# A change to a kernel

A Trainium2 kernel in Tile for eight cores. Each change is traced through the code before it is run; then its result is given, and at the end why.

## The inputs

From the reference program:

~~~python
kernel_name = 'mk_flamingo_gated_d2_seqx_r8_b66513'
~~~

The reference program's inputs, by name, type and shape, before any split over the cores:

~~~text
x: bfloat16 [4, 256, 512]
ctx_4096: bfloat16 [4, 64, 512]
g_xattn: bfloat16 [2]
g_ffn: bfloat16 [2]
L0_xattn_Wq: bfloat16 [512, 4096]
L0_xattn_bq: bfloat16 [4096]
L0_xattn_Wkv: bfloat16 [512, 2048]
L0_xattn_bkv: bfloat16 [2048]
L0_xattn_Wo: bfloat16 [4096, 512]
L0_xattn_bo: bfloat16 [512]
L0_ffn_w_gate_up: bfloat16 [2752, 512]
L0_ffn_w_down: bfloat16 [512, 1376]
L1_xattn_Wq: bfloat16 [512, 4096]
L1_xattn_Wk: bfloat16 [512, 1024]
L1_xattn_Wv: bfloat16 [512, 1024]
L1_xattn_Wo: bfloat16 [4096, 512]
L1_xattn_q_norm_w: bfloat16 [128]
L1_xattn_k_norm_w: bfloat16 [128]
L1_ffn_base_W: bfloat16 [512, 512]
L1_ffn_gate_W: bfloat16 [28, 512]
L1_ffn_lora_A: bfloat16 [28, 8, 512]
L1_ffn_lora_B: bfloat16 [28, 512, 8]
~~~

## The kernel

This version passes the check below. Parts that the changes do not touch are left out, as marked.

~~~python
import math
from contextlib import ExitStack
from concourse import bass, mybir
from concourse.libnrt import (
    PhysicalAddress,
    get_dma_mask_from_physical,
    logical_to_physical_core_id,
)
from concourse.masks import make_identity
F32 = mybir.dt.float32
BF = mybir.dt.bfloat16
AF = mybir.ActivationFunctionType
OP = mybir.AluOpType
AX = mybir.AxisListType
PAIRS = ("core_a", "core_b")
# ... lines 16 to 53 stand in the diff
        "x": (PAIRS, None, None),
        "ctx_4096": (PAIRS, None, None),
        "L0_xattn_Wq": (None, "hbm"),
        "L0_xattn_bq": ("hbm",),
        "L0_xattn_Wo": ("hbm", None),
        "L1_xattn_Wq": (None, "hbm"),
        "L1_xattn_Wk": (None, "hbm"),
        "L1_xattn_Wv": (None, "hbm"),
        "L1_xattn_Wo": ("hbm", None),
    }
def _target(arm, rank):
    chip = arm.logical - arm.logical % 8
    dst = logical_to_physical_core_id(
        (chip + rank) % 128, arm.node_id_4, trn_type="TRN2"
    )
    mask = get_dma_mask_from_physical(arm.pa.phys, dst)
    return PhysicalAddress.from_phys(dst), mask
def kernel(tc, ins, outs):
    nc = tc.nc
    out = outs[0][:]
    ins = {k: v[:] for k, v in ins.items()}
    pid = nc.partition_id()
    par = pid % 2
    POOL = mybir.EngineType.Pool
    ET = mybir.EngineType
    with ExitStack() as es:
        cp = es.enter_context(tc.tile_pool(name="const", bufs=1))
        wp = es.enter_context(tc.tile_pool(name="wts", bufs=1))
        ap = es.enter_context(tc.tile_pool(name="acts", bufs=1))
        tp = es.enter_context(tc.tile_pool(name="tmp", bufs=3))
        pa = es.enter_context(
            tc.tile_pool(name="pa", bufs=1, space=bass.MemoryType.PSUM)
        )
        ps2 = es.enter_context(tc.tile_pool(name="ps2", bufs=1, space=bass.MemoryType.PSUM))
        es.enter_context(tc.manual_schedule(engines={ET.PE, ET.Activation, ET.DVE, ET.Pool, ET.SP}))
# ... lines 89 to 92 left out
        def bank(which, shape, dt=F32):
            if which >= 4:
                return pair(which - 4, 512 if dt is F32 else 1024, dt)[:, 0, 0:shape[1]]
            return pa.tile(shape, dt, tag=f"b{which}", name=f"ps_b{which}")
        def pst(n=1024, which=None, dt=BF):
            if which is None:
                which = turn["t"]
                turn["t"] ^= 1
            return bank(which + 2, [128, n], dt)
        def acc(which=None):
            if which is None:
                which = turn["a"]
                turn["a"] ^= 1
            return bank(which, [128, 512])
        def copy(eng, dst, src):
            return eng.copy(dst, src) if eng is act else eng.tensor_copy(dst, src)
# ... lines 109 to 163 left out
        gwT = wp.tile([128, 4, 28], BF, name="gwT")
# ... lines 165 to 168 left out
        ident = cp.tile([128, 128], BF, name="ident")
        make_identity(nc, ident[:])
# ... lines 171 to 191 left out
        recv_b = ap.tile([128, 512], BF, name="recv_b")
        recv_f = [ap.tile([128, 8, 256], BF, name=f"recv_f{j}") for j in range(2)]
        for j in range(2):
            pool.memset(recv_f[j][:], 0.0)
        vz = ap.tile([128, 2, 512], BF, name="vz")
        pool.memset(vz[:], 0.0)
        wk1 = wp.tile([128, 4, 512], BF, tag="wC", name="wk1")
        wv1 = wp.tile([128, 4, 512], BF, tag="wD", name="wv1")
        wq1 = wp.tile([128, 4, 2048], BF, tag="wB", name="wq1")
        wo1 = wp.tile([128, 16, 512], BF, tag="wA", name="wo1")
        lbn = wp.tile([112, 128, 8], BF, name="lbn")
        lbp = wp.tile([112, 8, 128], BF, name="lbp")
        lb = wp.tile([112, 2, 512], BF, name="lb")
        def transpose4(dst, src, eng=dve):
            p = pst(512)
            for k in range(4):
                pe.transpose(p[:, k * 128:(k + 1) * 128], src[:, k * 128:(k + 1) * 128], ident[:])
            copy(eng, dst, p[:].rearrange("p (k t) -> p k t", k=4))
        ctxT = ap.tile([128, 4, 64], BF, name="ctxT")
        xT = ap.tile([128, 4, 2, 128], BF, tag="xv", name="xT")
        bT = cp.tile([128, 32], F32, name="bT")
        te = cp.tile([128, 4], F32, name="te")
        tg = cp.tile([128, 4], F32, name="tg")
        xb = ap.tile([128, 512], F32, name="xb")
        kT0 = ap.tile([128, 4, 64], BF, name="kT0")
        vT0 = ap.tile([128, 4, 64], BF, name="vT0")
        qT0 = ap.tile([128, 16, 2, 128], BF, tag="q", name="qT0")
        vw = ap.tile([128, 8, 512], BF, tag="vo", name="vw")
# ... lines 220 to 226 stand in the diff
            shared_outs=[recv_a[:], xs[1][:], recv_b[:], recv_f[0][:], recv_f[1][:], wgA[:], wuA[:], wdA[:], wbA[:]],
            sems=10,
        ) as cc:
            def send_partner(dst, src, slot):
                for arm in tc.SwitchCoreId([POOL]):
                    pa_, mask = _target(arm, (arm.logical % 8) ^ 1)
                    cc.remote_dma(dst, src, remote_sem=cc.sems[slot], pid=pa_.pnc, routing_id=pa_.rid, dma_engine_mask=mask)
            def recv(dst, slot):
                cc.wait_inc(cc.sems[slot], 16, acquire=[dst])
            D = {}
            def small(key, w, bufs=3):
                D[key] = t = tp.tile([128, w], F32, tag=key.rstrip("0123456789"), name=key, bufs=bufs)
                return t
            def ss(eng, o, i, a, b=None, op0=OP.mult, op1=OP.add):
                eng.tensor_scalar(o, i, a, b, op0, *(() if b is None else (op1,)))
            def t4(key, b, src, n=128):
                D[key] = p = bank(b, [128, 4 * n], BF)
                for k in range(4):
                    pe.transpose(p[:, k * n:(k + 1) * n], src[0:n, k * 128:(k + 1) * 128], ident[0:n, 0:n])
            wz = ap.tile([128, 512], BF, name="wz")
            dve.memset(wz[:], 0.0)
            D["warm"] = pair(1)[:, 0, :]
            def warm(m):
                for _ in range(m):
                    pe.matmul(D["warm"][:], wz[:, 0:128], wz[:], start=True, stop=True)
            warm(8)
            xr = {0: x_own, 1: x_oth}
            def ln_steps(pre, src):
                def b_(w):
                    D[pre, "st", w] = t = tp.tile([128, 6], F32, tag="bst", name="st")
                    dve.bn_stats(t[:], src(w)[:])
                def a_(w):
                    D[pre, "mv", w] = t = tp.tile([128, 2], F32, tag="bmv", name="mv")
                    dve.bn_aggr(t[:], D[pre, "st", w][:])
                def l_(w):
                    D[pre, "rs", w] = t = tp.tile([128, 1], F32, tag="brs", name="rs")
                    act.activation(t[:], D[pre, "mv", w][:, 1:2], AF.Ln, bias=eps5[:])
                def e_(w):
                    r = D[pre, "rs", w][:]
                    act.activation(r, r, AF.Exp, scale=-0.5)
                def x_(w):
                    D[pre, "xl", w] = t = tp.tile([128, 512], BF, tag="h", name="xl")
                    dve.tensor_scalar(t[:], src(w)[:], D[pre, "mv", w][:, 0:1], D[pre, "rs", w][:], OP.subtract, OP.mult)
                return b_, a_, l_, e_, x_
            lnz, lny = ln_steps("z", lambda w: xr[w]), ln_steps("y", lambda w: x2)
# ... lines 272 to 281 left out
            def ZT(e, b, w):
                if w == 2:
                    t4(("zt", w), b, ctx, 64)
                    warm(3)
                else:
                    t4(("zt", w), b, D["z", "xl", w])
            def ZC(e, b, w):
                copy(e, ctxT[:] if w == 2 else xT[:, :, w, :], D["zt", w][:].rearrange("p (k t) -> p k t", k=4))
            def ZR(e, b):
                D["zr"] = p = bank(b, [128, 1024], BF)
                pe.transpose(p[:, 0:32], rows[:], ident[0:32, 0:32])
            def ZRE(e, b):
                dve.tensor_copy(bT[:], D["zr"][:, 0:32])
            def ZTA(e, b):
                act.activation(te[:], gates[:], AF.Exp, scale=-2.0)
            def ZTD(e, b):
                dve.tensor_scalar(te[:], te[:], 1e30, 1.0, OP.min, OP.add)
                dve.reciprocal(te[:], te[:])
                dve.tensor_scalar(tg[:], te[:], 2.0, -1.0, OP.mult, OP.add)
            def ZXA(e, b):
                pool.tensor_scalar(xb[:], bo[:], tg[:, 0:1], None, OP.mult)
            def ZXB(e, b):
                pool.tensor_tensor(xb[:], xb[:], x_own[:], OP.add)
            def ZK(e, b, i):
                D["zk", i] = p = bank(b, [128, 512])
# ... lines 307 to 311 left out
            def ZKE(e, b, i):
                bcol = 16 + 4 * i
                dve.tensor_tensor(
                    (kT0, vT0)[i][:], D["zk", i][:, 0:256].rearrange("p (h t) -> p h t", h=4),
                    bT[:, bcol:bcol + 4].unsqueeze(2).broadcast_to([128, 4, 64]), OP.add)
            def ZQ(e, b, t):
                D["zq", t] = p = bank(b, [128, 512])
# ... lines 319 to 323 left out
            def ZQE(e, b, t):
                for j in range(2):
                    h = 2 * t + j
                    src = D["zq", t][:, j * 256:(j + 1) * 256].rearrange("p (b t) -> p b t", b=2)
                    if e is act:
                        act.activation(qT0[:, h, :, :], src, AF.Identity, bias=bT[:, h:h + 1])
                    else:
                        ss(dve, qT0[:, h, :, :], src, bT[:, h:h + 1], op0=OP.add)
            def ZS(e, b, i):
                D["zs", i] = p = bank(b, [128, 512])
# ... lines 334 to 338 left out
            def ZM(e, b, i):
                dve.tensor_reduce(small(f"zmx{i}", 8, 4)[:], z3(i), AX.X, OP.max)
            def ZU(e, b, i):
                D["zu", i] = t = tp.tile([128, 8, 64], F32, tag="f", name="sb0")
                dve.tensor_tensor(t[:], z3(i), D[f"zmx{i}"][:].unsqueeze(2).broadcast_to([128, 8, 64]), OP.subtract)
            def ZP(e, b, i):
                D["ze", i] = t = tp.tile([128, 8, 64], BF, tag="qsq", name="e0", bufs=5)
                act.activation(t[:], D["zu", i][:], AF.Exp, scale=ISQ)
            def ZSM(e, b, i):
                dve.tensor_reduce(small(f"zsm{i}", 8, 4)[:], D["ze", i][:], AX.X, OP.add)
            def ZRC(e, b, i):
                dve.reciprocal(small(f"zrc{i}", 8, 4)[:], D[f"zsm{i}"][:])
            def ZN(e, b, i):
                D["zp", i] = t = tp.tile([128, 8, 64], BF, tag="pn0", name="pn0", bufs=4)
                e.tensor_tensor(t[:], D["ze", i][:], D[f"zrc{i}"][:].unsqueeze(2).broadcast_to([128, 8, 64]), OP.mult)
            def ZNT(e, b, i):
                t4(("zn", i), b, D["zp", i][:].rearrange("p h t -> p (h t)"))
            def ZNE(e, b, i):
                copy(e, pT0[:, i // 2, i % 2 * 4:i % 2 * 4 + 4, :], D["zn", i][:].rearrange("p (k t) -> p k t", k=4))
            def ZW(e, b, j):
                D["zw", j] = p = bank(b, [128, 512])
                for i in range(2):
                    pe.matmul(p[i * 64:(i + 1) * 64, :], vT0[:, j // 2, :], wo0[:, 2 * j + i, :], start=True, stop=True)
            def ZWE(e, b, j):
                copy(e, vw[:, j, :], D["zw", j][:])
            def ZO(e, b, i):
                blk, j = divmod(i, 10)
                if j == 0:
                    D["zo", blk] = bank(b, [128, 512])
# ... lines 368 to 372 left out
            def ZSC(e, b):
                copy(e, snd_a[:], D["zo", 1][:])
            def ZSD(e, b):
                send_partner(recv_a[:], snd_a[:], 0)
            def ZRV(e, b):
                recv(recv_a[:], 0)
            def ZRI(e, b):
                pe.matmul(D["zo", 0][:], ident[:], recv_a[:], start=False, stop=True)
            def last64(q, i):
                return slice((2 * q + i) * 172 + 108, (2 * q + i) * 172 + 172)
            def FT(e, b, w):
                D["ft", w] = p = bank(b, [128, 1024], BF)
                if w == 2:
                    for r in range(8):
                        pe.transpose(p[:, r * 64:(r + 1) * 64], wdn[:, r * 172:r * 172 + 128], ident[0:64, 0:64])
                    for q in range(4):
                        for i in range(2):
                            pe.transpose(p[i * 64:(i + 1) * 64, 512 + q * 64:576 + q * 64], wdn[:, last64(q, i)], ident[0:64, 0:64])
                    return
                for x, m in ((0, 128), (1, 44)):
                    for k in range(4):
                        o = k * 172 + x * 128
                        pe.transpose(p[:, o:o + m], (wg, wu)[w][0:m, x, k * 128:(k + 1) * 128], ident[0:m, 0:m])
            def FE(e, b, w):
                p = D["ft", w]
                if w == 2:
                    copy(e, wdS[:, 0:8, :].rearrange("p c d -> p (c d)"), p[:, 0:512])
                    ss(dve, wdS[:, 8:12, :].rearrange("p c d -> p (c d)"), p[:, 512:768], fresh[:])
                else:
                    copy(e, (wgS, wuS)[w][:].rearrange("p k j -> p (k j)"), p[:, 0:688])
            sent = ((wgA, wgS, 4), (wuA, wuS, 5), (wdA, wdS, 6), (wbA, wbS, 9))
            def FS(e, b, w):
                dst, src, slot = sent[w]
                cc.remote_dma_broadcast_einops(dst[:], src[:].rearrange("p a b -> p (a b)"), remote_sem=cc.sems[slot],
                                               repeat="R p f -> S p R f")
            def FR(e, b, w):
                recv(sent[w][0][:], sent[w][2])
# ... lines 410 to 416 stand in the diff
                    for k in range(4):
                        pe.transpose(p[:, o + k * m:o + (k + 1) * m], src[:, k * 128:(k + 1) * 128], ident[0:m, 0:m])
            def WE(e, b):
                p = D["wt"]
                copy(e, wbS[:, :, 0:64], p[:, 0:256].rearrange("p (k n) -> p k n", k=4))
                copy(e, wbS[:, :, 64:92], p[:, 256:368].rearrange("p (k n) -> p k n", k=4))
                copy(e, gwT[:].rearrange("p k n -> p (k n)"), p[:, 368:480])
            def load_after(last, out, in_):
                w_ = ld(out=out, in_=in_)
                tc.add_manual_dep(w_.ins, last.ins.name,
                                  mybir.DependencyInfo(mybir.DependencyClass.Sync, mybir.DependencyReason.DATA),
                                  reason="transfers between cores go first")
            def load_kv1(last, w, m):
                for k in range(4):
                    load_after(last, w[:, k, :], kin(ins[m])[:, k, :])
            def load_l1(last):
                for q in range(4):
                    load_after(last, lbn[q * 28:(q + 1) * 28, :, :], ins["L1_ffn_lora_B"][:, q * 128:(q + 1) * 128, :])
                wq1_d = kin(ins["L1_xattn_Wq"])
                for c in range(4):
                    for k in range(4):
                        ld(out=wq1[:, k, c * 512:(c + 1) * 512], in_=wq1_d[:, k, c * 512:(c + 1) * 512])
                wo1_d = kin(ins["L1_xattn_Wo"])
                for c in range(16):
                    ld(out=wo1[:, c, :], in_=wo1_d[:, c, :])
            def LB(e, b):
                pool.tensor_copy(lbp[:], lbn[:].rearrange("e o r -> e r o"))
                for i in range(2):
                    for q in range(4):
                        ld(out=lb[:, i, q * 128:(q + 1) * 128], in_=lbp[q * 28 + i * 14:q * 28 + i * 14 + 14, :, :])
            def X2(e, b):
                load_l1(dve.scalar_tensor_tensor(x2[:], D["zo", 0][:], tg[:, 0:1], xb[:], OP.mult, OP.add))
            def YB(e, b):
                lny[0](0)
            def YA(e, b):
                lny[1](0)
            def YL(e, b):
# ... lines 454 to 478 stand in the diff
                g_mm(i, wgA, p[:, 0, :])
            def GU(e, b, i):
                g_mm(i, wuA, D["g", i][:, 1, :])
            def GS(e, b, i):
                D["sg", i] = sg = tp.tile([128, 512], F32, tag="f", name="sg")
                act.activation(sg[:], D["g", i][:, 0, :], AF.Silu)
            def GM(e, b, i):
                dve.tensor_tensor(hT[:, i * 4:i * 4 + 4, :].rearrange("p c t -> p (c t)"), D["sg", i][:], D["g", i][:, 1, :], OP.mult)
            def YD(e, b, c):
                if c == 0:
                    D["py"] = bank(b, [128, 512])
                pe.matmul(D["py"][:], hT[:, c, :], wdA[:].rearrange("p r (c d) -> p r c d", c=12)[:, :, c, :], start=c == 0, stop=c == 11)
            x3T, recv_x = [t[:, 0:256].bitcast(BF).rearrange("p (k t) -> p k t", k=4) for t in xs]
            ns = [t[:, 256:260] for t in xs]
            srcs = {0: x3T, 1: recv_x, 2: ctxT}
            x3b = ap.tile([128, 512], F32, name="x3b")
            wqk = cp.tile([128, 1], F32, name="wqk")
            b2s = cp.tile([128, 2], F32, name="b2s")
            kT1 = ap.tile([128, 4, 384], BF, tag="pk", name="kT1")
            v1 = ap.tile([128, 2, 512], BF, tag="xv", name="v1")
            qT1 = ap.tile([128, 2, 16, 128], BF, tag="q", name="qT1")
            rq = ap.tile([128, 2, 16], F32, name="rq")
            oT1 = ap.tile([128, 2, 16, 128], BF, tag="vo", name="oT1")
            snd_b = ap.tile([128, 512], BF, tag="snd", name="snd_b")
            units = [(blk, g, jj) for blk in (1, 0) for g in range(4) for jj in range(2)]
            n = len(units)
            def X3(e, b):
# ... lines 506 to 514 stand in the diff
            def LV(e, b):
                act.activation(small("lv3", 1)[:], D["sv3"][:], AF.Ln, bias=eps5[:], scale=1.0 / 512)
            def NS0(e, b):
                act.activation(ns[0][:, 0:1], D["lv3"][:], AF.Exp, scale=-0.5)
            def NS1(e, b):
                act.activation(ns[0][:, 1:2], D["lv3"][:], AF.Exp, bias=l128[:], scale=-1.0)
            def NS2(e, b):
                ss(dve, ns[0][:, 2:3], D["lv3"][:], -0.5)
            def NS3(e, b):
                ss(dve, ns[0][:, 3:4], D["lv3"][:], -0.5, lisq[:])
            def BB(e, b):
                D["b2"] = p = bank(b, [128, 1024], BF)
                pe.transpose(p[:, 0:32], rows2[:], ident[0:32, 0:32])
# ... lines 528 to 539 stand in the diff
                recv(xs[1][:], 1)
            def kv(w, which, b, weight):
                if w == 2:
                    p = bank(b, [128, 512])
                    D["k", w], D["v", w] = p[0:64, :], p[64:128, :]
                    for k in range(4):
                        for wt, o in ((wk1, "k"), (wv1, "v")):
                            pe.matmul(D[o, w], ctxT[:, k, :], wt[:, k, :], start=k == 0, stop=k == 3)
                    return
                if w == 1:
                    D[which, w] = bank(b, [128, 512])[:]
                elif which == "k":
                    p = pair(b)
                    D["k", w], D["v", w] = p[:, 0, :], p[:, 1, :]
                for k in range(4):
                    pe.matmul(D[which, w], srcs[w][:, k, :], weight[:, k, :], start=k == 0, stop=k == 3)
            def PK(e, b, w):
                kv(w, "k", b, wk1)
            def PV(e, b, w):
                kv(w, "v", b, wv1)
            def rows_of(w):
                return 64 if w == 2 else 128
            def KSQ(e, b, w):
                D["ksq", w] = t = tp.tile([128, 512], F32, tag="f", name="ksq")
                act.activation(t[0:rows_of(w), :], D["k", w], AF.Square)
            def VC(e, b, w):
                pv = D["v", w]
                if w == 2:
                    act.copy(vz[0:64, 0, :], pv)
                    act.copy(vz[64:128, 1, :], pv)
                else:
                    act.activation(v1[:, w, :], pv, AF.Copy, scale=ns[w][:, 0:1])
            def KSS(e, b, w):
                m = rows_of(w)
                dve.tensor_reduce(small(f"kss{w}", 4)[0:m, :], D["ksq", w][0:m, :].rearrange("p (h d) -> p h d", h=4), AX.X, OP.add)
            def RKL(e, b, w):
                m = rows_of(w)
                act.activation(small(f"rk{w}", 4)[0:m, :], D[f"kss{w}"][0:m, :], AF.Ln, bias=eps6[0:m, :], scale=1.0 / 128 if w == 2 else ns[w][:, 1:2])
            def RKE(e, b, w):
                r = D[f"rk{w}"][0:rows_of(w), :]
                act.activation(r, r, AF.Exp, scale=-0.5, **({} if w == 2 else {"bias": ns[w][:, 2:3]}))
            def KN(e, b, w):
                D["kn", w] = kn = tp.tile([128, 512], BF, tag="h", name="kn")
                m = rows_of(w)
                dve.tensor_tensor(kn[0:m, :].rearrange("p (h d) -> p h d", h=4), D["k", w].rearrange("p (h d) -> p h d", h=4),
                                  D[f"rk{w}"][0:m, :].unsqueeze(2).broadcast_to([m, 4, 128]), OP.mult)
            def KT(e, b, w):
                t4(("kt", w), b, D["kn", w], rows_of(w))
            def KE(e, b, w):
                p3 = D["kt", w][:].rearrange("p (h t) -> p h t", h=4)
                if w == 2:
                    ss(dve, kT1[:, :, 0:64], p3, wqk[:])
                    ss(dve, kT1[:, :, 320:384], p3, wqk[:])
                else:
                    ss(dve, kT1[:, :, 64 + w * 128:192 + w * 128], p3, wqk[:])
# ... lines 595 to 601 left out
            def QA(e, b, i):
                D["q", i] = bank(b, [128, 512])
                q_mm(i, 0)
            def QB(e, b, i):
# ... lines 606 to 608 left out
            def QE(e, b, i):
                copy(e, q_dst(i), D["q", i][:])
            def QS(e, b, i):
                D["qs", i] = sq = tp.tile([128, 512], BF, tag="qsq", name="qsq", bufs=5)
                if e is act:
                    act.activation(sq[:], D["q", i][:], AF.Square)
                else:
                    pool.tensor_tensor(sq[:], q_dst(i), q_dst(i), OP.mult)
# ... lines 617 to 619 left out
            def RM(e, b, i):
                blk, g0, g1 = rq_groups(i)
                D["rm", i] = p = bank(b, [128, 512])
# ... lines 623 to 626 left out
            def RL(e, b, i):
                blk, g0, g1 = rq_groups(i)
                act.activation(rq[:, blk, g0 * 4:g1 * 4], D["rm", i][:, 0:(g1 - g0) * 4], AF.Ln, bias=eps6[:], scale=ns[blk][:, 1:2])
            def RE(e, b, i):
                blk, g0, g1 = rq_groups(i)
                r = rq[:, blk, g0 * 4:g1 * 4]
                act.activation(r, r, AF.Exp, bias=ns[blk][:, 3:4], scale=-0.5)
            def A(e, b, u):
# ... lines 635 to 639 left out
            def M(e, b, u):
                dve.tensor_reduce(small(f"m2{u}", 2, 4)[:], D["s", u][:, :, 0:320], AX.X, OP.max)
# ... lines 642 to 644 left out
            def NB(e, b, u):
                dve.scalar_tensor_tensor(small(f"nb{u}", 2, 4)[:], D[f"m2{u}"][:], -1.0, rq_u(u), OP.mult, OP.mult)
            def E(e, b, u):
                D["pr", u] = pr = tp.tile([128, 2, 320], BF, tag="pr", name="pr", bufs=5)
                sm = small(f"sm{u}", 2, 5)
                for i in range(2):
                    act.activation(pr[:, i, :], D["s", u][:, i, 0:320], AF.Exp, bias=D[f"nb{u}"][:, i:i + 1],
                                   scale=rq_u(u)[:, i:i + 1], accum_out=sm[:, i:i + 1])
            def RC(e, b, u):
                dve.reciprocal(small(f"rc{u}", 2, 5)[:], D[f"sm{u}"][:])
            def N0(e, b, u, i=0):
                pr = D["pr", u]
                ss(e, pr[:, i, :], pr[:, i, :], D[f"rc{u}"][:, i:i + 1])
            def N1(e, b, u):
                N0(e, b, u, 1)
            def B(e, b, u):
                pr = D["pr", u][:].rearrange("p i k -> p (i k)")
                D["t", u] = p = bank(b, [128, 640], BF)
                for dcol, scol in ((0, 0), (128, 384), (256, 128), (384, 512), (512, 256)):
                    pe.transpose(p[:, dcol:dcol + 128], pr[:, scol:scol + 128], ident[:])
            def PT(e, b, u):
                D["pt", u] = pT = tp.tile([128, 640], BF, tag="pT", name="pT", bufs=4)
                dve.tensor_copy(pT[:], D["t", u][:])
            def C(e, b, u):
                blk, g, jj = units[u]
                if b is not None:
                    D["po", blk, g] = bank(b, [128, 512])
                o = D["po", blk, g][:, jj * 256:(jj + 1) * 256]
                pT, gs = D["pt", u], slice(g * 128, (g + 1) * 128)
# ... lines 674 to 679 left out
            def OV(e, b, u):
                blk, g, jj = units[u]
                h0, nh, c = (g * 4, 4, 0) if u < n - 2 else (g * 4 + jj * 2, 2, jj * 256)
                copy(e, oT1[:, blk, h0:h0 + nh, :].rearrange("p h t -> p (h t)"), D["poc", u][:, c:c + nh * 128])
            def D_(e, b, u):
                blk, g, jj = units[u]
                if b is not None:
                    D["o", blk] = bank(b, [128, 512])
                for h in range(g * 4 + jj * 2, g * 4 + jj * 2 + 2):
                    pe.matmul(D["o", blk][:], oT1[:, blk, h, :], wo1[:, h, :], start=h == 0, stop=h == 15)
            def SB(e, b):
                copy(e, snd_b[:], D["o", 1][:])
                send_partner(recv_b[:], snd_b[:], 2)
            def RB(e, b):
                recv(recv_b[:], 2)
            def XB(e, b):
                ss(pool, x3b[:], recv_b[:], tg[:, 1:2])
                pool.tensor_tensor(x3b[:], x3b[:], x3[:], OP.add)
            steps = {f.__name__.rstrip("_"): f for f in (
                ZB, ZA, ZL, ZE, ZX, ZT, ZC, ZR, ZRE, ZTA, ZTD, ZXA, ZXB, ZK, ZKE, ZQ, ZQE, ZS, ZM, ZU, ZP, ZSM, ZRC, ZN, ZNT, ZNE,
                ZW, ZWE, ZO, ZSC, ZSD, ZRV, ZRI, FT, FE, FS, FR, WM, WT, WE, LB, YB, YA, YL, YE, YX, TLS, TLE, YT, YC, GG, GU, GS, GM, YD,
                X3, NMU, XC, SQV, LV, BB, BBS, XT, XE, SEND, RECV, PK, PV, KSQ, VC, KSS, RKL, RKE, KN, KT, KE,
                QA, QB, QE, QS, RM, RL, RE, A, M, NB, E, RC, N0, N1, B, PT, C, OV, D_, SB, RB, XB)}
            steps.update(NS0=NS0, NS1=NS1, NS2=NS2, NS3=NS3, X3=X3, X2=X2)
            x3 = ap.tile([128, 512], F32, name="x3")
            engines = {"A": act, "D": dve, "P": pool, "T": pe, "-": None}
            for entry in SCHEDULE.split():
                f, arg, eng, b = entry.split(":")
                steps[f](engines[eng], int(b) if b else None, *([int(arg)] if arg else []))
            q0 = D["o", 0]
            def warm4(n, b):
                p = acc(b)
                for _ in range(n):
                    pe.matmul(p[:], ident[:], wo1[:, 0, :], start=True, stop=True)
            x4 = ap.tile([128, 512], F32, tag="r24", name="x4")
# ... lines 715 to 724 stand in the diff
            rs4 = tp.tile([128, 1], F32, tag="rs4", name="rs4")
# ... lines 726 to 754 stand in the diff
            hlT = tp.tile([112, 2, 128], BF, tag="hlT", name="hlT")
            warm4(2, 1)
# ... lines 757 to 777 stand in the diff
                    for j in range(2):
                        nc.sync.dma_start(out=of[:, 0, cols[j]], in_=y[j][:])
                    for j in range(2):
                        cc.wait_inc(cc.sems[(3, 7)[j]], 7 * 8, acquire=[recv_f[j][:]])
                        nc.sync.dma_start(out=of[:, 1:8, cols[j]], in_=recv_f[j][:, 1:8, :])
                else:
                    pa_, mask = _target(arm, 0)
                    engs = [e for e in range(16) if mask >> e & 1][:8]
                    for j in range(2):
                        cc.remote_dma(recv_f[j][:, me, :], y[j][:], remote_sem=cc.sems[(3, 7)[j]], local_sem=cc.sems[8], pid=pa_.pnc,
                                      routing_id=pa_.rid, dma_engine_mask=sum(1 << e for e in engs))
                    cc.wait_inc(cc.sems[8], 16, acquire_for_writing=[y[0][:], y[1][:]], block_collective=True)
~~~

## The check

Each version is built for the chip and then run in the instruction-level simulator with its race detector on. The run must end, and the outputs must be finite and agree with the reference within bounds. A version can fail by a data race, a semaphore race, a deadlock, NaN or inf, wrong values, a read of memory that it has not written, or a refusal by the build. The simulator fills memory that was never written with NaN and refuses most reads of bytes that still belong to an earlier tile. Tile gives a tile its slot at its first write; tiles of one tag take their slots in the order in which the code first writes them, while other ready work may be reordered; a deadlock over slots is found when the kernel is built.

## Change 1, to the kernel above

~~~diff
--- before.py
+++ after.py
@@ -16,38 +16,39 @@
 ISQ = 128.0 ** -0.5
 SCHEDULE = """
 ZB:0:D: ZB:1:D: ZT:2:T:3 ZA:0:D: ZA:1:D: ZL:0:A: ZL:1:A: ZE:0:A: ZE:1:A: ZX:0:D: ZX:1:D: ZT:0:T:2 ZC:2:A: ZT:1:T:1
-ZC:0:A: ZR::T:3 ZC:1:D: ZRE::D: ZQ:0:T:1 ZQ:2:T:3 ZQE:0:A: ZQ:1:T:2 ZQE:2:A: ZTA::A: ZK:0:T:1 ZTD::D: ZQE:1:A:
-ZQ:3:T:3 ZKE:0:D: ZXA::P: ZQ:4:T:1 ZQE:3:A: ZXB::P: ZQ:5:T:2 ZQE:4:A: ZS:2:T:3 ZQE:5:A: ZS:0:T:1 ZM:2:D: ZQ:6:T:0
-ZM:0:D: ZQ:7:T:2 ZU:2:D: ZQE:6:A: ZU:0:D: ZP:2:A: ZK:1:T:3 ZQE:7:D: ZP:0:A: FT:1:T:1 FT:0:T:0 ZSM:2:D: FE:1:A:
-ZS:3:T:2 ZKE:1:D: ZS:1:T:5 FE:0:A: FT:2:T:4 ZM:3:D: FS:0:P: ZRC:2:D: ZW:1:T:0 ZU:3:D: ZN:2:P: ZW:3:T:3 ZWE:1:A:
-ZW:2:T:1 ZM:1:D: ZW:0:T:2 ZP:3:A: BB::T:0 ZWE:3:D: ZWE:0:A: ZSM:3:D: ZWE:2:A: ZW:4:T:3 ZW:5:T:2 BBS::D: ZWE:4:A:
-ZNT:2:T:1 ZRC:3:D: ZU:1:D: ZN:3:P: ZWE:5:A: ZW:7:T:3 ZNE:2:D: ZP:1:A: ZW:6:T:0 ZSM:0:D: WT::T:1 ZWE:7:A: ZNT:3:T:2
-ZSM:1:D: WE::A: ZO:10:T:5 ZO:11:T: ZRC:0:D: ZNE:3:D: ZO:12:T: ZN:0:P: ZWE:6:A: ZRC:1:D: ZO:13:T: FE:2:D: ZO:14:T:
-ZO:15:T: ZN:1:P: ZO:16:T: ZO:17:T: ZNT:0:T:0 ZSC::A: ZNE:0:D: ZNT:1:T:2 FR:0:-: ZSD::P: ZO:00:T:0 ZNE:1:D: FS:1:P:
-ZO:01:T: FS:2:P: ZO:02:T: ZO:03:T: ZO:04:T: ZO:05:T: ZO:06:T: ZO:07:T: ZRV::-: ZRI::T: WM:0:T:2 X2::D: WM:1:T:1 YB::D:
-WM:2:T:0 YA::D: PK:2:T:1 YL::A: YE::A: YX::D: TLS::A: WM:3:T:0 YT::T:2 VC:2:A: YC::D: GG:0:T:1 KSQ:2:A: FR:1:-:
-KSS:2:D: GU:0:T: GG:1:T:0 GS:0:A: GM:0:D: GU:1:T: GG:2:T:1 GS:1:A: FR:2:-: GM:1:D: GU:2:T: YD:0:T:2 LB::P: GS:2:A:
-YD:1:T: YD:2:T: TLE::A: GM:2:D: YD:3:T: YD:4:T: YD:5:T: YD:6:T: YD:7:T: YD:8:T: RKL:2:A: YD:9:T: RKE:2:A: YD:10:T:
-KN:2:D: YD:11:T: X3::D: KT:2:T:1 KE:2:D: NMU::D: XC::D: SQV::A: XT::T:1 LV::A: XE::D: NS0::A: NS1::A: NS2::D: NS3::D:
-PK:0:T:1 SEND::-: PV:0:T: QA:01:T:1 KSQ:0:A: RECV::-: FS:3:P: PK:1:T:2 VC:0:A: KSS:0:D: RKL:0:A: QA:10:T:0 KSQ:1:A:
-QB:10:T: RKE:0:A: KSS:1:D: QA:11:T:3 QS:10:A: QE:10:D: QB:01:T: RKL:1:A: KN:0:D: QB:11:T: RKE:1:A: FR:3:-: QE:01:A:
-QA:12:T:0 KN:1:D: QE:11:A: QS:01:P: KT:0:T:1 KT:1:T:2 KE:0:D: QB:12:T: KE:1:D: QS:11:P: QA:13:T:1 QE:12:D: A:0:T:1
-A:2:T:0 QS:12:P: M:0:D: RM:11:T:0 RM:10:T:2 PV:1:T:3 RL:11:A: RL:10:A: M:2:D: RE:11:A: RE:10:A: QB:13:T: NB:0:D:
-NB:2:D: VC:1:A: QA:00:T:2 QE:13:D: E:0:A: QB:00:T: QS:13:P: QA:03:T:1 QE:00:D: E:2:A: A:1:T:1 RC:0:D: QB:03:T: N1:0:D:
-QS:00:P: M:1:D: RM:12:T:2 QE:03:A: QA:02:T:3 RC:2:D: NB:1:D: N0:2:D: RL:12:A: N0:0:P: A:3:T:0 N1:2:D: E:1:A: RM:00:T:2
-B:2:T:1 M:3:D: QB:02:T: QS:03:P: PT:2:D: RE:12:A: B:0:T:0 RL:00:A: RC:1:D: A:4:T:1 NB:3:D: QE:02:A: N0:1:D: PT:0:D:
-C:2:T:2 RE:00:A: N1:1:D: QS:02:P: E:3:A: C:0:T:0 M:4:D: B:1:T:3 NB:4:D: PT:1:D: E:4:A: RM:02:T:1 A:5:T:0 RC:3:D:
-N1:3:D: N0:3:P: C:1:T: M:5:D: OV:1:A: A:6:T:1 RC:4:D: NB:5:D: N1:4:D: RL:02:A: B:3:T:3 N0:4:P: M:6:D: E:5:A: D:0:T:0
-D:1:T: PT:3:D: NB:6:D: B:4:T:1 RE:02:A: RC:5:D: E:6:A: N1:5:D: A:7:T:0 N0:5:P: PT:4:D: C:3:T: M:7:D: C:4:T:1 OV:3:A:
-A:10:T:1 RC:6:D: NB:7:D: N1:6:D: B:5:T:3 N0:6:P: E:7:A: M:10:D: D:2:T: D:3:T: PT:5:D: NB:10:D: B:6:T:2 RC:7:D: E:10:A:
-N1:7:D: N0:7:P: A:8:T:0 PT:6:D: C:5:T: M:8:D: C:6:T:2 OV:5:A: B:7:T:3 RC:10:D: NB:8:D: N1:10:D: A:9:T:1 N0:10:P:
-E:8:A: PT:7:D: D:4:T: M:9:D: D:5:T: B:10:T:3 NB:9:D: RC:8:D: E:9:A: N0:8:D: A:11:T:0 N1:8:D: PT:10:D: C:7:T: M:11:D:
-B:8:T:1 OV:7:A: C:10:T:3 RC:9:D: A:13:T:1 NB:11:D: N1:9:D: N0:9:P: E:11:A: PT:8:D: D:6:T: M:13:D: D:7:T: B:9:T:1
-NB:13:D: RC:11:D: SB::A: N0:11:D: C:8:T:2 N1:11:D: E:13:A: PT:9:D: A:12:T:0 B:11:T:0 M:12:D: C:9:T: PT:11:D: OV:9:A:
-A:14:T:1 NB:12:D: RC:13:D: C:11:T: M:14:D: E:12:A: N0:13:P: D:8:T:2 OV:11:D: D:9:T: RB::-: XB::P: NB:14:D: RC:12:D:
-A:15:T:0 N1:13:D: E:14:A: N0:12:D: D:10:T: N1:12:D: M:15:D: D:11:T: B:12:T:3 RC:14:D: NB:15:D: N1:14:D: E:15:A:
-B:13:T:0 N0:14:D: PT:12:D: B:14:T:1 PT:13:D: C:12:T:3 PT:14:D: C:13:T: RC:15:D: C:14:T:1 N0:15:D: OV:13:A: N1:15:D:
-B:15:T:0 OV:14:D: D:12:T: PT:15:D: D:13:T: C:15:T:0 D:14:T: OV:15:A: D:15:T:
+ZC:0:A: ZR::T:3 ZC:1:D: ZRE::D: ZQ:1:T:1 ZQ:3:T:3 ZQE:1:D: ZQ:0:T:2 ZQE:3:D: ZTA::A: ZTD::D: ZK:0:T:1 ZQE:0:A:
+ZQ:2:T:3 ZKE:0:D: ZXA::P: ZQ:5:T:1 ZQE:2:A: ZXB::P: ZK:1:T:2 ZQE:5:A: ZS:0:T:3 ZKE:1:D: ZS:2:T:0 ZM:0:D: ZQ:4:T:1
+ZM:2:D: ZQ:7:T:2 ZU:0:D: ZQE:4:A: ZU:2:D: ZP:0:A: ZQ:6:T:3 ZQE:7:D: ZP:2:A: FT:1:T:0 ZSM:0:D: ZQE:6:A: BB::T:2 FE:1:D:
+ZW:1:T:1 ZW:0:T:5 BBS::D: ZWE:1:A: ZS:3:T:3 ZSM:2:D: ZS:1:T:2 ZWE:0:A: FT:0:T:1 ZM:3:D: ZW:3:T:0 FE:0:A: ZRC:2:D:
+ZU:3:D: ZW:2:T:5 ZN:2:P: FT:2:T:4 ZWE:3:A: ZM:1:D: ZP:3:A: ZW:4:T:3 FS:0:P: FE:2:D: ZNT:2:T:0 ZWE:2:A: ZW:5:T:1
+ZSM:3:D: ZWE:4:A: ZWE:5:A: ZNE:2:D: ZW:6:T:3 ZRC:3:D: ZRC:0:D: ZW:7:T:5 ZN:3:D: ZWE:6:A: ZN:0:P: WT::T:1 ZO:10:T:0
+ZWE:7:A: ZU:1:D: ZNT:3:T:3 WE::A: ZO:11:T: ZNE:3:D: ZO:12:T: ZNT:0:T:2 ZP:1:A: ZO:13:T: ZNE:0:D: ZO:14:T: ZSM:1:D:
+ZO:15:T: ZO:16:T: ZO:17:T: ZRC:1:D: ZO:00:T:2 ZN:1:D: ZSC::A: ZO:01:T: FR:0:-: ZO:02:T: ZO:03:T: ZSD::P: ZNT:1:T:0
+FS:1:P: FS:2:P: ZNE:1:D: ZO:04:T: ZO:05:T: ZO:06:T: ZO:07:T: ZRV::-: ZRI::T: WM:0:T:0 X2::D: WM:1:T:1 WM:2:T:0 YB::D:
+WM:3:T:2 YA::D: PK:2:T:0 YL::A: YE::A: YX:1:D: TLS::A: YX:0:D: YT:1:T:2 YT:0:T:1 YC:1:D: YC:0:D: KSQ:2:A: GG:1:T:1
+VC:2:A: KSS:2:D: GU:1:T: FR:1:-: GG:0:T:0 GS:1:A: GM:1:D: GU:0:T: GG:2:T:1 GS:0:A: GM:0:D: FR:2:-: GU:2:T: YD:0:T:1
+GS:2:A: YD:1:T: LB::P: YD:2:T: TLE::A: GM:2:D: YD:3:T: YD:4:T: YD:5:T: YD:6:T: YD:7:T: YD:8:T: RKL:2:A: YD:9:T:
+RKE:2:A: YD:10:T: KN:2:D: YD:11:T: WM:4:T:2 X3::D: WM:5:T:3 KT:2:T:2 NMU::D: XC:1:D: WM:6:T:1 SQV::A: XC:0:D: KE:2:D:
+XT:1:T:3 XT:0:T:0 WM:7:T:1 XE:1:A: XE:0:D: LV::A: PK:0:T:1 NS0::A: NS3::D: NS1::A: NS2::D: SEND::-: QA:01:T:1 QB:01:T:
+PV:0:T: QE:01:A: QS:01:P: RECV::-: PK:1:T:1 KSQ:0:A: VC:0:A: KSS:0:D: FS:3:P: QA:10:T:0 KSQ:1:A: QA:13:T:3 RKL:0:A:
+KSS:1:D: QB:13:T: RKE:0:A: KN:0:D: RKL:1:A: QA:11:T:2 QE:13:A: QB:11:T: RKE:1:A: QS:13:P: KT:0:T:3 KN:1:D: QE:11:A:
+QB:10:T: FR:3:-: KE:0:D: KT:1:T:1 QS:11:P: QS:10:A: QE:10:D: QA:03:T:2 QA:12:T:3 KE:1:D: RM:10:T:0 A:0:T:1 RL:10:A:
+QB:12:T: M:0:D: RE:10:A: A:1:T:0 QE:12:A: RM:11:T:0 QB:03:T: NB:0:D: M:1:D: E:0:A: QS:12:P: QA:02:T:3 QE:03:D:
+QB:02:T: RL:11:A: NB:1:D: QS:03:P: RC:0:D: A:2:T:1 E:1:A: N0:0:D: QE:02:D: PV:1:T:0 M:2:D: QS:02:P: RE:11:A: RM:12:T:3
+VC:1:A: A:3:T:0 RC:1:D: NB:2:D: N1:0:D: QA:00:T:2 N0:1:D: E:2:A: M:3:D: B:0:T:0 QB:00:T: N1:1:D: PT:0:D: B:1:T:1
+RL:12:A: RC:2:D: QE:00:A: NB:3:D: A:4:T:1 N1:2:D: N0:2:P: PT:1:D: RM:02:T:3 RE:12:A: C:0:T:0 E:3:A: M:4:D: C:1:T:
+QS:00:P: B:2:T:1 NB:4:D: OV:1:D: E:4:A: A:5:T:0 RC:3:D: PT:2:D: D:0:T:0 N0:3:P: M:5:D: RM:00:T:1 RL:02:A: C:2:T:2
+RL:00:A: RC:4:D: A:6:T:1 NB:5:D: RE:02:A: N1:4:D: N0:4:P: E:5:A: N1:3:D: D:1:T: M:6:D: B:3:T:1 NB:6:D: B:4:T:3 PT:3:D:
+RE:00:A: E:6:A: A:7:T:0 RC:5:D: PT:4:D: N0:5:P: C:3:T: N1:5:D: C:4:T:3 M:7:D: OV:3:A: A:8:T:1 RC:6:D: B:5:T:1 NB:7:D:
+N1:6:D: N0:6:P: E:7:A: M:8:D: D:2:T: D:3:T: PT:5:D: B:6:T:2 NB:8:D: RC:7:D: E:8:A: N1:7:D: A:9:T:0 N0:7:P: PT:6:D:
+C:5:T: M:9:D: C:6:T:2 OV:5:A: A:10:T:1 RC:8:D: NB:9:D: N1:8:D: N0:8:P: B:7:T:1 E:9:A: M:10:D: D:4:T: D:5:T: PT:7:D:
+NB:10:D: RC:9:D: A:11:T:0 N1:9:D: E:10:A: N0:9:P: B:8:T:1 M:11:D: C:7:T: PT:8:D: OV:7:A: B:9:T:3 NB:11:D: RC:10:D:
+A:12:T:1 E:11:A: N1:10:D: N0:10:P: PT:9:D: D:6:T: M:12:D: D:7:T: B:10:T:3 RC:11:D: NB:12:D: SB::A: N1:11:D: N0:11:P:
+A:13:T:0 PT:10:D: E:12:A: C:8:T:2 M:13:D: C:9:T: B:11:T:3 OV:9:D: C:10:T:0 A:14:T:1 NB:13:D: PT:11:D: E:13:A: D:8:T:2
+RC:12:D: M:14:D: N0:12:P: C:11:T: D:9:T: N1:12:D: RB::-: OV:11:A: NB:14:D: RC:13:D: N1:13:D: XB::P: A:15:T:0 E:14:A:
+N0:13:D: D:10:T: M:15:D: B:12:T:0 B:13:T:3 NB:15:D: PT:12:D: E:15:A: D:11:T: PT:13:D: C:12:T:0 RC:14:D: N0:14:D:
+C:13:T: N1:14:D: RC:15:D: B:14:T:3 N0:15:D: OV:13:A: N1:15:D: PT:14:D: B:15:T:1 D:12:T: PT:15:D: C:14:T:3 C:15:T:1
+OV:14:A: D:13:T: OV:15:D: D:14:T: D:15:T:
 """
 def input_shard_spec():
     return {
@@ -220,7 +221,7 @@
         pT0 = ap.tile([128, 2, 8, 128], BF, tag="pk", name="pT0")
         snd_a = ap.tile([128, 512], BF, tag="snd", name="snd_a")
         x2 = ap.tile([128, 512], F32, tag="r24", name="x2")
-        x2T = ap.tile([128, 4, 128], BF, tag="x24", name="x2T")
+        x2T = [ap.tile([128, 2, 128], BF, tag=f"x24{h}", name=f"x2T{h}") for h in range(2)]
         hT = ap.tile([128, 12, 128], BF, name="hT")
         with tc.collective(
             replica_groups=[list(range(8))],
@@ -410,7 +411,7 @@
             def WM(e, b, i):
                 p = bank(b, [128, 512])
                 for _ in range(2):
-                    pe.matmul(p[:], wz[:, 0:128], wz[:], start=True, stop=True)
+                    pe.matmul(p[:, 0:384], wz[:, 0:128], wz[:, 0:384], start=True, stop=True)
             def WT(e, b):
                 D["wt"] = p = bank(b, [128, 1024], BF)
                 for src, m, o in ((wb, 64, 0), (la, 28, 256), (gw, 28, 368)):
@@ -454,25 +455,31 @@
                 lny[2](0)
             def YE(e, b):
                 lny[3](0)
-            def YX(e, b):
-                lny[4](0)
+            def YX(e, b, h):
+                D["xl2", h] = t = tp.tile([128, 256], BF, tag="hh", name="xl2", bufs=4)
+                dve.tensor_scalar(t[:], x2[:, h * 256:(h + 1) * 256], D["y", "mv", 0][:, 0:1], D["y", "rs", 0][:], OP.subtract, OP.mult)
             def TLS(e, b):
                 act.preload_act_table_set("silu_and_others")
             def TLE(e, b):
                 act.preload_act_table_set("natural_log_exp_and_others")
-            def YT(e, b):
-                t4("yt", b, D["y", "xl", 0])
-            def YC(e, b):
-                copy(e, x2T[:], D["yt"][:].rearrange("p (k t) -> p k t", k=4))
+            def half_t(src, b):
+                p = bank(b, [128, 256], BF)
+                for k in range(2):
+                    pe.transpose(p[:, k * 128:(k + 1) * 128], src[:, k * 128:(k + 1) * 128], ident[:])
+                return p
+            def YT(e, b, h):
+                D["yt", h] = half_t(D["xl2", h], b)
+            def YC(e, b, h):
+                copy(e, x2T[h][:], D["yt", h][:].rearrange("p (k t) -> p k t", k=2))
             def g_mm(i, w, p):
                 wv = w[:].rearrange("p r (k j) -> p r k j", k=4)
                 for c in range(4):
                     for k in range(4):
                         if i < 2:
-                            pe.matmul(p[:, c * 128:(c + 1) * 128], wv[:, i * 4 + c, k, 0:128], x2T[:, k, :], start=k == 0, stop=k == 3)
+                            pe.matmul(p[:, c * 128:(c + 1) * 128], wv[:, i * 4 + c, k, 0:128], x2T[k // 2][:, k % 2, :], start=k == 0, stop=k == 3)
                             continue
                         for x in range(2):
-                            pe.matmul(p[x * 64:(x + 1) * 64, c * 128:(c + 1) * 128], wv[:, 2 * c + x, k, 108:172], x2T[:, k, :],
+                            pe.matmul(p[x * 64:(x + 1) * 64, c * 128:(c + 1) * 128], wv[:, 2 * c + x, k, 108:172], x2T[k // 2][:, k % 2, :],
                                       start=k == 0, stop=k == 3)
             def GG(e, b, i):
                 D["g", i] = p = pair(b)
@@ -506,9 +513,14 @@
                 dve.scalar_tensor_tensor(x3[:], D["py"][:], tg[:, 2:3], x2[:], OP.mult, OP.add, accum_out=small("sx3", 1)[:])
             def NMU(e, b):
                 ss(dve, small("nmu3", 1)[:], D["sx3"][:], -1.0 / 512)
-            def XC(e, b):
-                D["xl"] = t = tp.tile([128, 512], BF, tag="h", name="xl3")
-                ss(dve, t[:], x3[:], D["nmu3"][:], op0=OP.add)
+            def centre(e, dst, src, nmu):
+                if e is act:
+                    act.activation(dst, src, AF.Identity, bias=nmu)
+                else:
+                    ss(dve, dst, src, nmu, op0=OP.add)
+            def XC(e, b, h):
+                D["xl", h] = t = tp.tile([128, 256], BF, tag="hh", name="xl3", bufs=4)
+                centre(e, t[:], x3[:, h * 256:(h + 1) * 256], D["nmu3"][:])
             def SQV(e, b):
                 jk3 = tp.tile([128, 512], F32, tag="f", name="jk3")
                 act.activation(jk3[:], x3[:], AF.Square, bias=D["nmu3"][:], accum_out=small("sv3", 1)[:])
@@ -528,12 +540,10 @@
             def BBS(e, b):
                 dve.tensor_copy(b2s[:], D["b2"][:, 0:2])
                 dve.tensor_tensor(wqk[:], b2s[:, 0:1], b2s[:, 1:2], OP.mult)
-            def XT(e, b):
-                D["xt"] = p = bank(b, [128, 512], BF)
-                for k in range(4):
-                    pe.transpose(p[:, k * 128:(k + 1) * 128], D["xl"][:, k * 128:(k + 1) * 128], ident[:])
-            def XE(e, b):
-                dve.tensor_copy(x3T, D["xt"][:].rearrange("p (k t) -> p k t", k=4))
+            def XT(e, b, h):
+                D["xt", h] = half_t(D["xl", h], b)
+            def XE(e, b, h):
+                copy(e, x3T[:, 2 * h:2 * h + 2, :], D["xt", h][:].rearrange("p (k t) -> p k t", k=2))
             def SEND(e, b):
                 send_partner(xs[1][:], xs[0][:], 1)
             def RECV(e, b):
@@ -715,10 +725,14 @@
             sx = tp.tile([128, 1], F32, tag="sx", name="sx")
             nmu = tp.tile([128, 1], F32, tag="nmu", name="nmu")
             dve.scalar_tensor_tensor(x4[:], q0[:], tg[:, 1:2], x3b[:], OP.mult, OP.add, accum_out=sx[:])
-            warm4(5, 1)
+            warm4(4, 1)
             dve.tensor_scalar(nmu[:], sx[:], -1.0 / 512, None, OP.mult)
-            xl4 = tp.tile([128, 512], BF, tag="h", name="xl4")
-            dve.tensor_scalar(xl4[:], x4[:], nmu[:], None, OP.add)
+            xl4 = [tp.tile([128, 256], BF, tag="hh", name="xl4", bufs=4) for _ in range(2)]
+            for h, e in enumerate((dve, act)):
+                centre(e, xl4[h][:], x4[:, h * 256:(h + 1) * 256], nmu[:])
+            x4T = [ap.tile([128, 2, 128], BF, tag=f"x24{h}", name=f"x4T{h}") for h in range(2)]
+            for h, e in enumerate((dve, act)):
+                copy(e, x4T[h][:], half_t(xl4[h], 2 + h)[:].rearrange("p (k t) -> p k t", k=2))
             sv = tp.tile([128, 1], F32, tag="sv", name="sv")
             jk = tp.tile([128, 512], F32, tag="f", name="jk")
             act.activation(jk[:], x4[:], AF.Square, bias=nmu[:], accum_out=sv[:])
@@ -726,29 +740,26 @@
             act.activation(rs4[:], sv[:], AF.Ln, bias=eps5[:], scale=1.0 / 512)
             act.activation(rs4[:], rs4[:], AF.Exp, scale=-0.5)
             rh = tp.tile([128, 3], F32, tag="rh", name="rh")
-            x4T = ap.tile([128, 4, 128], BF, tag="x24", name="x4T")
-            transpose4(x4T[:], xl4)
             dve.tensor_scalar(rh[:, 1:2], rs4[:], -1.0, None, OP.mult)
             dve.tensor_scalar(rh[:, 2:3], rs4[:], tg[:, 3:4], None, OP.mult)
-            warm4(2, 1)
-            pl, pf = acc(0), pst(512, None, F32)
+            warm4(1, 1)
+            pl, pf, lg = acc(0), bank(2, [128, 512]), bank(3, [128, 28])
             w4 = wbA[:].rearrange("p r (k n) -> p r k n", k=4)
             for k in range(4):
-                pe.matmul(pl[:, 224:252], x4T[:, k, :], gwT[:, k, :], start=k == 0, stop=k == 3)
+                pe.matmul(lg[:], x4T[k // 2][:, k % 2, :], gwT[:, k, :], start=k == 0, stop=k == 3)
             for k in range(4):
-                pe.matmul(pl[:, 0:224], x4T[:, k, :], w4[:, :, k, 64:92], start=k == 0, stop=k == 3)
+                pe.matmul(pl[:, 0:224], x4T[k // 2][:, k % 2, :], w4[:, :, k, 64:92], start=k == 0, stop=k == 3)
             for k in range(4):
-                pe.matmul(pf[:], x4T[:, k, :], w4[:, :, k, 0:64], start=k == 0, stop=k == 3)
-            lg = pl[:, 224:252]
+                pe.matmul(pf[:], x4T[k // 2][:, k % 2, :], w4[:, :, k, 0:64], start=k == 0, stop=k == 3)
             m8 = tp.tile([128, 8], F32, tag="m8", name="m8")
-            dve.max(m8[:], lg)
+            dve.max(m8[:], lg[:])
             nm = tp.tile([128, 1], F32, tag="nm", name="nm")
             dve.tensor_scalar(nm[:], m8[:, 0:1], rh[:, 1:2], None, OP.mult)
             ex = tp.tile([128, 28], F32, tag="ex", name="ex")
-            act.activation(ex[:], lg, AF.Exp, bias=nm[:], scale=rs4[:])
+            act.activation(ex[:], lg[:], AF.Exp, bias=nm[:], scale=rs4[:])
             gm = tp.tile([128, 28], F32, tag="gm", name="gm")
             gs_ = tp.tile([128, 1], F32, tag="gs", name="gs")
-            dve.scalar_tensor_tensor(gm[:], lg, m8[:, 1:2], ex[:], OP.is_ge, OP.mult, accum_out=gs_[:])
+            dve.scalar_tensor_tensor(gm[:], lg[:], m8[:, 1:2], ex[:], OP.is_ge, OP.mult, accum_out=gs_[:])
             hl = tp.tile([128, 28, 8], BF, tag="hl", name="hl")
             dve.tensor_tensor(hl[:], pl[:, 0:224].rearrange("p (e r) -> p e r", r=8),
                               gm[:].unsqueeze(2).broadcast_to([128, 28, 8]), OP.mult)
@@ -757,21 +768,22 @@
             gr = tp.tile([128, 1], F32, tag="gr", name="gr")
             dve.reciprocal(gr[:], gs_[:])
             dve.scalar_tensor_tensor(gr[:], gr[:], 2.0, rh[:, 2:3], OP.mult, OP.mult)
-            p = pst(512)
+            p = bank(3, [128, 256], BF)
             hl2 = hl[:].rearrange("p e r -> p (e r)")
             for i in range(2):
                 pe.transpose(p[0:112, i * 128:(i + 1) * 128], hl2[:, i * 112:(i + 1) * 112], ident[:])
-            dve.tensor_copy(hlT[:], p[0:112, 0:256].rearrange("p (i t) -> p i t", i=2))
-            base = ap.tile([128, 512], F32, tag="snd", name="base")
-            dve.scalar_tensor_tensor(base[:], pf[:], rh[:, 2:3], x4[:], OP.mult, OP.add)
+            act.copy(hlT[:], p[0:112, 0:256].rearrange("p (i t) -> p i t", i=2))
+            base = [ap.tile([128, 256], F32, name=f"base{j}") for j in range(2)]
+            cols = [slice(j * 256, (j + 1) * 256) for j in range(2)]
+            for j in range(2):
+                dve.scalar_tensor_tensor(base[j][:], pf[:, cols[j]], rh[:, 2:3], x4[:, cols[j]], OP.mult, OP.add)
             y = [ap.tile([128, 256], BF, name=f"y{j}") for j in range(2)]
             for j in range(2):
                 p = pair(j)
                 for i in range(2):
-                    pe.matmul(p[:, 0, 0:256], hlT[:, i, :], lb[:, i, j * 256:(j + 1) * 256], start=i == 0, stop=i == 1)
-                dve.scalar_tensor_tensor(y[j][:], p[:, 0, 0:256], gr[:], base[:, j * 256:(j + 1) * 256], OP.mult, OP.add)
+                    pe.matmul(p[:, 0, 0:256], hlT[:, i, :], lb[:, i, cols[j]], start=i == 0, stop=i == 1)
+                dve.scalar_tensor_tensor(y[j][:], p[:, 0, 0:256], gr[:], base[j][:], OP.mult, OP.add)
             of = out.rearrange("b s d -> (b s) d").rearrange("(r p) d -> p r d", p=128)
-            cols = [slice(j * 256, (j + 1) * 256) for j in range(2)]
             for arm in tc.SwitchCoreId([POOL, ET.SP]):
                 me = arm.logical % 8
                 if me == 0:
~~~

### Trace

1. The diff, hunk by hunk.
 - SCHEDULE from line 2 on: reorders nearly every step. It touches PSUM tags b0..b3, the pairs, and the positions of FS/FR (semaphore slots 4, 5, 6, 9), ZSD/ZRV (0), SEND/RECV (1) and RB (2).
 - `x2T`: one [128,4,128] tile becomes two [128,2,128] tiles, tags x240 and x241.
 - WM: 384 columns instead of 512.
 - YX/YT/YC: split into halves, with tag "hh" (bufs 4) and `half_t`; `g_mm` reads `x2T[k // 2][:, k % 2, :]`.
 - `centre`, and XC/XT/XE in halves.
 - Tail: `xl4`, `x4T` in halves; `lg` in bank 3, `pf` in bank 2.
 - Tail end: `p = bank(3, ...)`, `act.copy(hlT...)`, `base` as two tiles, `cols` moved up.

2. Schedule, first part, banks. Does any new tile take a bank whose old tile is still read later in the code? Bank 1: ZT:1 read by ZC:1, then ZQ:1 by ZQE:1, ZK:0 by ZKE:0, ZQ:5 by ZQE:5, ZQ:4 by ZQE:4, ZW:1 by ZWE:1, FT:0 by FE:0, ZW:5 by ZWE:5, WT by WE. Each reader precedes the next writer. Bank 3: ZR, ZQ:3, ZQ:2, ZS:0 (ZM:0, ZU:0), ZQ:6, ZS:3 (ZU:3), ZW:4, ZW:6, ZNT:3; in order. Bank 2: ZQ:0, ZK:1, ZQ:7, BB (BBS), ZS:1 (ZU:1), ZNT:0 (ZNE:0), then ZO:00. Bank 0: ZS:2 (ZU:2), FT:1 (FE:1), ZW:3 (ZWE:3), ZNT:2 (ZNE:2), ZO:10 (ZSC), ZNT:1 (ZNE:1), WM:0. Bank 5 takes ZW:0, ZW:2, ZW:7, each evacuated before the next. No crossing in this part.

3. Schedule, sends. `sent[w]` gives wgA/wgS slot 4, wuA/wuS slot 5, wdA/wdS slot 6, wbA/wbS slot 9. FE:1 and FE:0 come before FS:0; FE:2 comes before FS:1 and FS:2; WE comes before FS:3. The sources are written before they are sent. FR:0 stands before ZSD and before GG:1, the first reader of `wgA`.

4. Schedule, consumers of the broadcasts. Which instruction first reads `wuA`, and does its wait come earlier? GU is `g_mm(i, wuA, D["g", i][:, 1, :])`, and the wait is `recv(sent[w][0][:], sent[w][2])` with w=1, which is `cc.wait_inc(cc.sems[5], 16, acquire=[wuA[:]])`. The old text has `KSQ:2:A: FR:1:-: KSS:2:D: GU:0:T:`: wait first. The new text has `GG:1:T:1 VC:2:A: KSS:2:D: GU:1:T: FR:1:-: GG:0:T:0`. The steps are emitted in text order by `for entry in SCHEDULE.split()`, so GU:1 is emitted before the only wait on slot 5.

5. How far does GU:1 reach? With i=1 it reads `wv[:, i * 4 + c, k, 0:128]`, so ranks r = 4, 5, 6, 7 at c = 0..3 and all four k. For k=0 it uses `x2T[0][:,0,:]`, for k=3 `x2T[1][:,1,:]`. Each rank slice is filled by that rank's FS:1 through `remote_dma_broadcast_einops(dst[:], ...)`. Sixteen slice reads per k-quartet therefore depend on sends from other cores.

6. Could another edge order those writes before GU:1? FR:0 waits on slot 4, which counts only FS:0, and FS:0 precedes FS:1 on each sender. ZRV waits on slot 0, the partner's ZSD alone, again issued before FS:1. FR:2 is later in the text. PE's own chain to GU:1 runs through ZRI, X2, YA, YX and YC, none of which waits on slot 5. The Trainium skill's page on DMA says that nothing orders DMAs across the 16 engines, and that the ordering available is the completion semaphore. So no edge exists from the peers' writes into `wuA` to GU:1's reads.

7. Does `acquire=[wuA[:]]` rescue the order? It puts the accesses that follow it in the code behind the wait. GU:0 and GU:2 follow FR:1 and are covered; GU:1 precedes it, so at most FR:1 itself is held behind GU:1. That does not hold back remote writes, which peers issue with their own FS:1. Finding: an unordered PE read of `wuA` against remote DMA writes.

8. What would the read see? FS:1 is issued before ZO:04, and GU:1 comes after the partner exchange and the layer norm, so in simulated time the bytes may well have landed, giving good values but still no order. If late, the bytes are NaN or partial. No initial write to `wuA` is printed; lines 171 to 191 are left out.

9. The remaining receives. FR:2 precedes YD:0, the first reader of `wdA`. FR:3 precedes the tail's `w4 = wbA[:]`. RECV precedes PK:1 and all use of `ns[1]`. RB precedes XB. Only slot 5 is out of place.

10. Layer halves. `xl2` tiles: YX:1 then YX:0, YT and YC in matching order; `half_t` writes [128,256] BF with k = 0, 1. YT:0 in bank 1 is read by YC:0 before YD:0 takes bank 1; GG:1 uses pair(1), not bank 1. Tag "hh" receives six tiles over four slots; `xl4` reuses the `xl2` slots, long since read by YT. x240/x241: `x4T` follows GU:2, the last reader of `x2T`. KT:2 in bank 2 follows WM:4; XT:0 in bank 0 follows KN:2, the last reader of the PK:2 tile. XE writes both halves of `x3T` and NS0..NS3 fill `ns[0]` before SEND.

11. WM with 384 columns stays in one 2 KiB bank and has no reader. Its operands `wz[:, 0:128]` and `wz[:, 0:384]` are written by the memset.

12. Tail. `half_t(xl4[h], 2 + h)` takes banks 2 and 3; D:8 put `D["o", 0]` in bank 2, and x4 reads it before. `lg` in bank 3 follows the copy of `x4T[1]`; `p = bank(3, ...)` follows the last `lg` read, in `gm`. `pf` in bank 2 is read by `base`. The Vector reads take one PSUM tensor input each, and the bf16 transposes use even unit-step runs. `cols` is defined before `base` is filled and before the final DMAs. These places are sound.

13. Weighing. One fault: GU:1 reads `wuA` ahead of FR:1, on every core and every schedule, since GU:1 precedes FR:1 in the code. The missing edge does not depend on timing, so the race detector should report PE's read against the incoming broadcast. A report of unwritten or unacquired memory is the second possibility, if the check on reads meets it first. The forecast is a data race.

Verdict before the run: it fails with a data race (chance of passing: 4 in 100).

### Result

The version failed with a data race.

~~~text
concourse.bass_interp.WorkerRaceCondition: Worker process crashed during simulation: 1 (exit code 1), 2 (exit code 1), 3 (exit code 1), 5 (exit code 1), 6 (exit code 1), 7 (exit code 1), 8 (exit code 1)
Worker 1 raised bass_rust.RaceCondition: Multi-core race on wuA_166: prior op issued by core 4, current op issued by core 0 (detected on core 0)
READ(wuA_166) without proper synchronization with prior op WRITE(wuA_166) that updates collective_5_88 to 12, but this READ only waited on collective_5_88 >= 0.
Prior Instruction I-1163 :  PL RemoteDMABroadcastHostgenTriggerAnt wait:S[DMAHOSTGEN2_88]>=16 out=[dt.bfloat16@wuA_166_set:[[5504, 128], [1, 5504]]] in=[dt.bfloat16@wuS_162_set:[[688, 128], [1, 688]]] contiguous_bytes=1376 remote_sem=106 remote_sem_name=collective_5_88 local_sem_update=SyncUpdate(sync_type='semaphore', id=134, ant_name='DMAHOSTGEN3_88', update_mode='sem-add-imm', update_value=16, update_reg=None) src_stride_d=0 src_stride_i=262144 src_stride_j=0 dst_stride_s=1376 dst_stride_i=262144 dst_stride_j=0 dim_i=128 dim_j=1 dst_shared=False cce=0 cce_dtype=0 replica_group_size=8 port_p [cut]
Current Instruction I-5737 :  PE Ldweights wait:S[DMAHOSTGEN3_88]>=16 in=[dt.bfloat16@wuA_166_set+2752:[[5504, 128], [1, 128]]] tile_size=(128, 128) tile_position=(0, 0)  layer=timed_kernel
Prior Instruction Traceback:
File "kernel.py", line 718, in kernel
steps[f](engines[eng], int(b) if b else None, *([int(arg)] if arg else []))
File "kernel.py", line 407, in FS
cc.remote_dma_broadcast_einops(dst[:], src[:].rearrange("p a b -> p (a b)"), remote_sem=cc.sems[slot],
~~~

## Why change 1 failed

Another version passed the same check. Against the failing version:

~~~diff
--- before.py
+++ after.py
@@ -26,7 +26,7 @@
 ZO:15:T: ZO:16:T: ZO:17:T: ZRC:1:D: ZO:00:T:2 ZN:1:D: ZSC::A: ZO:01:T: FR:0:-: ZO:02:T: ZO:03:T: ZSD::P: ZNT:1:T:0
 FS:1:P: FS:2:P: ZNE:1:D: ZO:04:T: ZO:05:T: ZO:06:T: ZO:07:T: ZRV::-: ZRI::T: WM:0:T:0 X2::D: WM:1:T:1 WM:2:T:0 YB::D:
 WM:3:T:2 YA::D: PK:2:T:0 YL::A: YE::A: YX:1:D: TLS::A: YX:0:D: YT:1:T:2 YT:0:T:1 YC:1:D: YC:0:D: KSQ:2:A: GG:1:T:1
-VC:2:A: KSS:2:D: GU:1:T: FR:1:-: GG:0:T:0 GS:1:A: GM:1:D: GU:0:T: GG:2:T:1 GS:0:A: GM:0:D: FR:2:-: GU:2:T: YD:0:T:1
+VC:2:A: KSS:2:D: FR:1:-: GU:1:T: GG:0:T:0 GS:1:A: GM:1:D: GU:0:T: GG:2:T:1 GS:0:A: GM:0:D: FR:2:-: GU:2:T: YD:0:T:1
 GS:2:A: YD:1:T: LB::P: YD:2:T: TLE::A: GM:2:D: YD:3:T: YD:4:T: YD:5:T: YD:6:T: YD:7:T: YD:8:T: RKL:2:A: YD:9:T:
 RKE:2:A: YD:10:T: KN:2:D: YD:11:T: WM:4:T:2 X3::D: WM:5:T:3 KT:2:T:2 NMU::D: XC:1:D: WM:6:T:1 SQV::A: XC:0:D: KE:2:D:
 XT:1:T:3 XT:0:T:0 WM:7:T:1 XE:1:A: XE:0:D: LV::A: PK:0:T:1 NS0::A: NS3::D: NS1::A: NS2::D: SEND::-: QA:01:T:1 QB:01:T:
~~~

The schedule line reads `GU:1:T: FR:1:-: GG:0:T:0`, and `steps[f](...)` emits steps in text order. `GU` calls `g_mm(i, wuA, ...)`; the only wait on `wuA` is `recv(sent[w][0][:], sent[w][2])` with w=1, slot 5. This `cc.wait_inc`, without `block_collective=True`, executes nothing itself. Of the accesses of the acquired buffer, it makes only the later ones wait, so GU:1, emitted earlier, carries none.

The message agrees: the PE Ldweights "only waited on collective_5_88 >= 0". Its start `wuA_166_set+2752` is 4*688: rank 4, c=0, k=0, the first slice GU:1 reads, and the racing write was issued by core 4. The `DMAHOSTGEN3_88` wait on the Ldweights is likely core 0's own broadcast, which says nothing about core 4.

The repair moves `FR:1:-:` before `GU:1:T:`, so all GU matmuls wait for slot 5's full 16. This cures the race. The rule comes from how `wait_inc` works and from the message; the Trainium skill's DMA page adds that only the full completion count shows that data has landed.

On a chip the harm is real, not only the checker's: no executed wait orders core 4's write before the read, so a late peer leaves the matmul with weights that have not arrived (not run).

The trace in hindsight. Steps 4 to 7 decided it: GU:1 emitted before FR:1, with no other edge. The message confirms the buffer, the engine and the remote writer, and closes step 13's alternative of a refused read in favour of the race.

Step 5 is false in "Sixteen slice reads per k-quartet": GU:1 makes 16 slice reads in all, four c times four k, hence four per quartet. Its "depend on sends from other cores" holds for all four ranks only on cores 0 to 3; on cores 4 to 7 one slice is the core's own.

In step 7's remark that "at most FR:1 itself is held behind GU:1", FR:1 is a marker that executes nothing. Step 7's finding stands.

Step 8's NaN remark rested on left-out lines and stays open.

To carry over. When a schedule is reordered, check for each buffer filled by remote sends that every step reading it, in text order, stands after the `wait_inc` that acquires it; moving the i=1 step ahead of i=0 also moves which step reads first.
